# A change to a kernel

A Trainium2 kernel in raw Bass. Each change is traced through the code before it is run; then its result is given, and at the end why.

## The inputs

The reference program's inputs, by name, type and shape:

~~~text
x: float32 [128, 128, 256]
adj: float32 [128, 128]
L0_gnn_w_qkv: float32 [256, 768]
L0_gnn_w_proj: float32 [256, 256]
L0_gnn_b_proj: float32 [256]
L0_gnn_ln_gamma: float32 [256]
L0_gnn_ln_beta: float32 [256]
L1_gnn_Wq: float32 [256, 256]
L1_gnn_Wk: float32 [256, 256]
L1_gnn_Wv: float32 [256, 256]
L2_gnn_W: float32 [256, 256]
L2_gnn_a: float32 [512, 1]
L2_gnn_beta: float32 [1]
L3_gnn_weight: float32 [256, 256]
L3_gnn_bias: float32 [256]
~~~

## The kernel

This version passes the check below. Parts that the changes do not touch are left out, as marked.

~~~python
import numpy as np
import concourse.bass as bass
from concourse import mybir
from contextlib import ExitStack
def gnn_stack(nc, x, adj, adj_t, w_qkv, w_proj, b_proj, gamma, beta_ln, w_q, w_k, w_v_t,
              w_gat, a_gat, beta_gat, w_out, b_out, out):
    f32 = mybir.dt.float32
    f32r = mybir.dt.float32r
    bf16 = mybir.dt.bfloat16
    ALU = mybir.AluOpType
    ACT = mybir.ActivationFunctionType
    AX = mybir.AxisListType
    B, N, D = x.shape
    H = 8
    HD = D // H
    C = D // 128
    PAIRS = B // 2
    RG = 128 // HD
    HC = H // RG
    W33 = HD + 1
    SCALE = float(HD) ** -0.5
    EPS = 1e-5
    MASKED = -1e30
    STREAMS = 6
# ... lines 25 to 27 left out
    with ctx:
        def sb(name, shape, dt=f32):
            return ctx.enter_context(nc.sbuf_tensor(name, shape, dt))
        def sem(name):
            return ctx.enter_context(nc.semaphore(name))
        def parts(name, shape):
            return [sb(f"{name}_{part}", shape, f32r) for part in ("hi", "lo")]
# ... lines 35 to 45 left out
        w_proj_p = parts("w_proj", [128, C, D])
        w_v_p = parts("w_v", [128, C, D])
# ... lines 48 to 51 left out
        b_proj_bc = sb("b_proj_bc", [128, D])
# ... lines 53 to 57 left out
        ident_b = sb("ident_b", [128, 128], bf16)
        mask_b = sb("mask_b", [128, N], bf16)
        ones = sb("ones", [128, 1])
# ... lines 61 to 64 left out
        xb = sb("xb", [128, 2, 2, D])
        x1 = sb("x1", [128, 2, 2, D])
        x2 = sb("x2", [128, 2, 2, D])
        x3 = sb("x3", [128, 2, 2, D])
        x3b = sb("x3b", [128, 2, D])
        x4 = sb("x4", [128, 2, 2, D])
        NORMS = 5
        LN_O = 4
# ... lines 73 to 78 left out
        h_t = [parts(f"h_t{k}", [128, C, 2 * N]) for k in range(3)]
        h_t1_full = sb("h_t1_full", [128, C, 2 * N])
        q_t = sb("q_t", [128, HC, 2 * N])
        k_diag = sb("k_diag", [128, HC, RG, 2 * N])
        v0 = sb("v0", [128, 2, 2, H, W33])
        BC = 2 * HC
# ... lines 85 to 89 left out
        o_t = parts("o_t", [128, 2, C, N])
        o = sb("o", [128, 2, D])
        o_res = sb("o_res", [128, 2, D])
        o_gam = sb("o_gam", [128, 2, D])
        g_t = sb("g_t", [128, C, 2 * N])
        v1 = sb("v1", [128, 2, D])
        rel = sb("rel", [128, 2, N])
        rel_sq = sb("rel_sq", [128, 2, N])
        sum_sq = sb("sum_sq", [128, 2])
        inv_norm = sb("inv_norm", [128, 2])
# ... lines 100 to 105 left out
        e_mask = sb("e_mask", [128, 2, N])
        e_neg_max = sb("e_neg_max", [128, 2])
        att = sb("att", [128, 2, N])
        att_sum = sb("att_sum", [128, 2])
        att_inv = sb("att_inv", [128, 2])
        att_t = sb("att_t", [128, 2, N])
        u = sb("u", [128, 2, D])
        u_neg = sb("u_neg", [128, 2, D])
        u_exp = sb("u_exp", [128, 2, D])
        x2_neg = sb("x2_neg", [128, 2, D])
        h3 = sb("h3", [128, 2, D])
        y_t = parts("y_t", [128, C, 2 * N])
        mid = ctx.enter_context(nc.psum_tensor("mid", [128, BC, 512], f32))
        bank4 = ctx.enter_context(nc.psum_tensor("bank4", [128, 512], f32))
        bank5 = ctx.enter_context(nc.psum_tensor("bank5", [128, 512], f32))
        bank6 = ctx.enter_context(nc.psum_tensor("bank6", [128, 512], f32))
        bank7 = ctx.enter_context(nc.psum_tensor("bank7", [128, 512], f32))
# ... lines 123 to 132 left out
        z_ready = [sem(f"z_ready{k}") for k in range(3)]
        h_t_psum = [sem(f"h_t_psum{k}") for k in range(3)]
        h_hi_ready = [sem(f"h_hi_ready{k}") for k in range(3)]
        h_lo_ready = [sem(f"h_lo_ready{k}") for k in range(3)]
        xb_ready, h1_full_ready = sem("xb_ready"), sem("h1_full_ready")
        q_psum, k_psum, v0_psum = sem("q_psum"), sem("k_psum"), sem("v0_psum")
        q_ready, k_ready, v0_ready = sem("q_ready"), sem("k_ready"), sem("v0_ready")
        scores_psum, max_ready = sem("scores_psum"), sem("max_ready")
        probs_ready, probs_t_psum, probs_t_ready = sem("probs_ready"), sem("probs_t_psum"), sem("probs_t_ready")
        heads_psum, inv_sum_ready, o_heads_ready = sem("heads_psum"), sem("inv_sum_ready"), sem("o_heads_ready")
        o_t_psum, o_hi_ready, o_lo_ready = sem("o_t_psum"), sem("o_hi_ready"), sem("o_lo_ready")
        o_psum, o_ready = sem("o_psum"), sem("o_ready")
        o_res_ready, o_gam_ready, x1_ready = sem("o_res_ready"), sem("o_gam_ready"), sem("x1_ready")
        g_psum, g_ready, v1_psum, v1_ready = sem("g_psum"), sem("g_ready"), sem("v1_psum"), sem("v1_ready")
        rel_psum, rel_ready, rel_sq_ready = sem("rel_psum"), sem("rel_ready"), sem("rel_sq_ready")
        sum_sq_psum, sum_sq_ready, inv_norm_ready = sem("sum_sq_psum"), sem("sum_sq_ready"), sem("inv_norm_ready")
        rel_v_psum, x2_ready = sem("rel_v_psum"), sem("x2_ready")
        hw_psum, hw_ready, hw_beta_ready, s_ready = (
            sem("hw_psum"), sem("hw_ready"), sem("hw_beta_ready"), sem("s_ready"))
        s2_psum, e_sum_ready, e_leaky_ready, e_mask_ready, e_max_ready = (
            sem("s2_psum"), sem("e_sum_ready"), sem("e_leaky_ready"), sem("e_mask_ready"), sem("e_max_ready"))
        att_ready, att_inv_ready, att_t_psum, att_t_ready = (
            sem("att_ready"), sem("att_inv_ready"), sem("att_t_psum"), sem("att_t_ready"))
        att_h_psum, u_ready, u_neg_ready, u_exp_ready, x2_neg_ready, x3_ready, x3b_ready = (
            sem("att_h_psum"), sem("u_ready"), sem("u_neg_ready"), sem("u_exp_ready"),
            sem("x2_neg_ready"), sem("x3_ready"), sem("x3b_ready"))
        shift3_ready, h3_ready, y_t_psum, y_hi_ready, y_lo_ready, y_psum, x4_ready = (
            sem("shift3_ready"), sem("h3_ready"), sem("y_t_psum"), sem("y_hi_ready"), sem("y_lo_ready"),
            sem("y_psum"), sem("x4_ready"))
        block = ctx.enter_context(nc.Block())
        def done(p, n=1):
            return (p + 1) * n
        def wait_before(eng, s, p, n=1):
            if not isinstance(p, int) or p > 0:
                eng.wait_ge(s, p * n)
        def streams(t):
            return [0 <= t - s < PAIRS for s in range(STREAMS)]
        def run(eng, step):
            for t in range(STREAMS):
                step(t, t % 2, streams(t))
            with eng.Fori(STREAMS, PAIRS - 1, 2) as t:
                step(t, 0, [True] * STREAMS)
                step(t + 1, 1, [True] * STREAMS)
            for t in range(PAIRS, PAIRS + STREAMS - 1):
                step(t, t % 2, streams(t))
        def both(row):
            return row[:].unsqueeze(1).to_broadcast([128, 2, row.shape[-1]])
        CONSTS = [
# ... lines 181 to 196 left out
        ALL_CONSTS = 16 * len(CONSTS)
        SPLIT = [(w_qkv_sb, w_qkv_p), (w_proj_sb, w_proj_p), (w_v_sb, w_v_p), (w_gat_sb, w_gat_p),
                 (w_out_sb, w_out_p), (w_qk_sb, w_qk_p)]
        @block.sync
        def _(sp):
            for i in range(2):
                sp.dma_start(x0[:, i], x_pairs[i]).then_inc(x_in[i], 16)
            for dst, src in CONSTS:
                sp.dma_start(dst[:], src).then_inc(const_in, 16)
            def step(t, par, load, store):
                p1, p5 = t - 1, t - 5
                peeled = isinstance(t, int)
                if load:
                    sp.wait_ge(z_ready[0], done(p1))
                    sp.wait_ge(xb_ready, done(p1))
                    sp.dma_start(x0[:, 1 - par], x_pairs[p1 + 2] if peeled else x_pairs[bass.ds(p1 + 2, 1)][0])\
                      .then_inc(x_in[1 - par], 16)
                if store:
                    sp.wait_ge(x4_ready, done(p5))
                    sp.dma_start(out_pairs[p5] if peeled else out_pairs[bass.ds(p5, 1)][0],
                                 x4[:, 1 - par]).then_inc(x_out[1 - par], 16)
            for t in range(STREAMS):
                step(t, t % 2, t >= 1, t >= 5)
            with sp.Fori(STREAMS, PAIRS - 3, 2) as t:
                step(t, 0, True, True)
                step(t + 1, 1, True, True)
            for t in range(PAIRS - 2, PAIRS + STREAMS - 1):
                step(t, t % 2, t == PAIRS - 2, True)
            for i in range(2):
                sp.wait_ge(x_out[i], 16 * (PAIRS // 2))
        @block.tensor
        def _(pe):
            def product(dst, lhs_t, rhs, pick_l, pick_r):
                terms = [(c, a, b) for c in range(C) for a, b in ((0, 0), (0, 1), (1, 0))]
                for n, (c, a, b) in enumerate(terms):
                    last = pe.matmul(dst, pick_l(lhs_t[a], c), pick_r(rhs[b], c),
                                     start=n == 0, stop=n == len(terms) - 1)
                return last
            def transposes(dst, src, k):
                for b in range(2):
                    for c in range(C):
                        last = pe.transpose(dst[:, (c * 2 + b) * N:(c * 2 + b + 1) * N],
                                            src[:, b, c * 128:(c + 1) * 128], ident[:])
                last.then_inc(h_t_psum[k], 1)
            def rows(dst, h, w, w0, signal):
                for b in range(2):
                    last = product(dst[:, b * D:(b + 1) * D], h, w,
                                   lambda a, c: a[:, c, b * N:(b + 1) * N], lambda a, c: a[:, c, w0:w0 + D])
                last.then_inc(signal, 1)
            def columns(dst, w, w0, h, signal):
                for j in range(C):
                    last = product(dst[:, j * 2 * N:(j + 1) * 2 * N], w, h,
                                   lambda a, c: a[:, c, w0 + j * 128:w0 + (j + 1) * 128], lambda a, c: a[:, c])
                last.then_inc(signal, 1)
# ... lines 251 to 260 left out
            def step(t, par, on):
# ... lines 262 to 265 left out
                def transpose_probs(s):
                    pe.wait_ge(probs_ready, done(p2, BC) - (BC - 1 - s))
                    for r in range(RG):
                        last = pe.transpose(mid[:, s, r * N:(r + 1) * N], probs[:, s, r], ident[:])
                    last.then_inc(probs_t_psum, 1)
                def heads_times_values(b):
                    pe.wait_ge(probs_t_ready, done(p2, BC) - HC * (1 - b))
                    for h in range(H):
                        last = pe.matmul(mid[:, b, h * W33:(h + 1) * W33], probs_t[:, b * HC + h // RG, h % RG],
                                         v0[:, par, b, h], start=True, stop=True)
                    last.then_inc(heads_psum, 1)
                if middle:
                    pe.wait_ge(q_ready, done(p2))
                    pe.wait_ge(k_ready, done(p2))
                    wait_before(pe, o_heads_ready, p2)
                    for b in range(2):
                        for hc in range(HC):
                            s = b * HC + hc
                            if s == 2:
                                wait_before(pe, o_lo_ready, p2)
                            if s == 3:
                                wait_before(pe, o_ready, p2)
                            pe.matmul(mid[:, s], ident_b[:], mask_b[:].unsqueeze(1).to_broadcast([128, RG, N]),
                                      start=True, stop=False)
                            last = pe.matmul(mid[:, s], q_t[:, hc, b * N:(b + 1) * N],
                                             k_diag[:, hc, :, b * N:(b + 1) * N], start=False, stop=True)
                            if s % 2 == 1:
                                last.then_inc(scores_psum, 1)
                if front:
                    pe.wait_ge(h_hi_ready[0], done(p1))
                    pe.wait_ge(h_lo_ready[0], done(p1))
                    if on_before[3]:
                        wait_before(pe, x2_ready, p3, 2)
                    elif on_before[1]:
                        wait_before(pe, k_ready, p1)
                    columns(bank6, w_qkv_p, 0, h_t[0], q_psum)
                if gat:
                    pe.wait_ge(z_ready[2], done(p4))
                    wait_before(pe, u_ready, p4)
                    transposes(bank4, z[2], 2)
                if middle:
                    transpose_probs(0)
                if last_layer:
                    pe.wait_ge(h3_ready, done(p5))
                    if on_before[0]:
                        pe.wait_ge(h_lo_ready[0], done(p1))
                    else:
                        wait_before(pe, x4_ready, p5)
                    for c in range(C):
                        for b in range(2):
                            last = pe.matmul(bank7[:, (c * 2 + b) * N:(c * 2 + b + 1) * N],
                                             h3[:, b, c * 128:(c + 1) * 128], adj_t_sb[:], start=True, stop=True)
                    last.then_inc(y_t_psum, 1)
                if front:
                    pe.wait_ge(q_ready, done(p1))
                    rows(bank6, h_t[0], w_qkv_p, 2 * D, v0_psum)
                if gat:
                    pe.wait_ge(h_hi_ready[2], done(p4))
                    pe.wait_ge(h_lo_ready[2], done(p4))
                    rows(bank4, h_t[2], w_gat_p, 0, hw_psum)
                if middle:
                    transpose_probs(1)
                if relation:
                    pe.wait_ge(z_ready[1], done(p3))
                    wait_before(pe, sum_sq_ready, p3)
                    transposes(bank5, z[1], 1)
                if last_layer:
                    pe.wait_ge(y_hi_ready, done(p5))
                    pe.wait_ge(y_lo_ready, done(p5))
                    rows(bank7, y_t, w_out_p, 0, y_psum)
                if front:
                    pe.wait_ge(v0_ready, done(p1))
                    columns(bank6, w_qkv_p, D, h_t[0], k_psum)
                if gat:
# ... lines 340 to 342 left out
                        last = pe.transpose(bank4[:, 256 + b * N:256 + (b + 1) * N],
                                            s_sb[:, b, 1:2].to_broadcast([128, 128]), ident[:])
                    last.then_inc(s2_psum, 1)
                if middle:
                    transpose_probs(2)
                if relation:
                    pe.wait_ge(h_hi_ready[1], done(p3))
                    pe.wait_ge(h_lo_ready[1], done(p3))
                    columns(bank5, w_qk_p, 0, h_t[1], g_psum)
                if middle:
                    transpose_probs(3)
                if relation:
                    pe.wait_ge(g_ready, done(p3))
                    for b in range(2):
                        for c in range(C):
# ... lines 358 to 374 left out
                if relation:
                    if front:
                        pe.wait_ge(k_ready, done(p1))
                    elif on_before[3]:
                        wait_before(pe, x2_ready, p3, 2)
                    rows(bank6, h_t[1], w_v_p, 0, v1_psum)
                if middle:
                    pe.wait_ge(o_heads_ready, done(p2))
                    for b in range(2):
                        for c in range(C):
                            last = pe.transpose(mid[:, 2, (b * C + c) * N:(b * C + c + 1) * N],
                                                o_heads[:, b, c * 128:(c + 1) * 128], ident[:])
                    last.then_inc(o_t_psum, 1)
                if entry:
                    pe.wait_ge(z_ready[0], done(p0))
                    if last_layer:
                        pe.wait_ge(x4_ready, done(p5))
                    elif on_before[0]:
                        wait_before(pe, h_lo_ready[0], p0)
                    transposes(bank7, z[0], 0)
                if relation:
                    pe.wait_ge(v1_ready, done(p3))
                    pe.wait_ge(rel_ready, done(p3))
                    for b in range(2):
# ... lines 399 to 401 left out
                    for b in range(2):
                        last = pe.matmul(bank5[:, 256 + b:257 + b], rel_sq[:, b], ones[:], start=True, stop=True)
                    last.then_inc(sum_sq_psum, 1)
                if middle:
                    pe.wait_ge(o_hi_ready, done(p2))
                    pe.wait_ge(o_lo_ready, done(p2))
                    for b in range(2):
                        last = product(mid[:, 3, b * D:(b + 1) * D], o_t, w_proj_p,
                                       lambda a, c: a[:, b, c], lambda a, c: a[:, c])
                    last.then_inc(o_psum, 1)
            run(pe, step)
        @block.scalar
        def _(act):
# ... lines 415 to 420 left out
            def step(t, par, on):
                p0, p1, p2, p3, p4, p5 = [t - s for s in range(STREAMS)]
                entry, front, middle, relation, gat, last_layer = on
                def relu_hi(k, p, bank, users):
                    act.wait_ge(h_t_psum[k], done(p))
                    for psum in users:
                        wait_before(act, psum, p)
                    act.activation(h_t[k][0][:], bank[:], ACT.Relu).then_inc(h_hi_ready[k], 1)
                def exps(s):
                    if s % 2 == 0:
                        act.wait_ge(max_ready, done(p2, 2) - (1 - s // 2))
                    wait_before(act, probs_t_psum, p2, BC)
                    for r in range(RG):
                        last = act.activation(probs[:, s, r], mid[:, s, r * N:(r + 1) * N], ACT.Exp,
                                              bias=neg_max[:, s, r:r + 1])
                    last.then_inc(probs_ready, 1)
                def copy_probs_t(s):
                    act.wait_ge(probs_t_psum, done(p2, BC) - (BC - 1 - s))
                    wait_before(act, heads_psum, p2, 2)
                    act.activation(probs_t[:, s], mid[:, s], ACT.Copy).then_inc(probs_t_ready, 1)
# ... lines 441 to 443 left out
                    exps(1)
                if front:
                    act.wait_ge(q_psum, done(p1))
                    act.activation(q_t[:], bank6[:], ACT.Copy, scale=SCALE).then_inc(q_ready, 1)
                if gat:
                    relu_hi(2, p4, bank4, [hw_psum])
                if middle:
                    copy_probs_t(0)
                if last_layer:
                    act.wait_ge(y_t_psum, done(p5))
                    wait_before(act, y_psum, p5)
                    act.activation(y_t[0][:], bank7[:], ACT.Copy).then_inc(y_hi_ready, 1)
                if middle:
                    exps(2)
                if front:
                    act.wait_ge(v0_psum, done(p1))
                    act.activation(v0[:, 1 - par, :, :, 0:HD], bank6[:].rearrange("p (b h d) -> p b h d", b=2, h=H),
                                   ACT.Copy).then_inc(v0_ready, 1)
                if middle:
                    exps(3)
                if gat:
                    act.wait_ge(hw_psum, done(p4))
                    act.activation(hw[:], bank4[:], ACT.Copy).then_inc(hw_ready, 1)
                if gat:
                    act.activation(hw_beta[:], bank4[:], ACT.Identity, scale=beta_gat_bc[:]).then_inc(hw_beta_ready, 1)
                if middle:
                    copy_probs_t(1)
                if relation:
                    relu_hi(1, p3, bank5, [v1_psum])
                    wait_before(act, rel_psum, p3)
                    act.activation(h_t1_full[:], bank5[:], ACT.Relu).then_inc(h1_full_ready, 1)
                if gat:
                    act.wait_ge(s2_psum, done(p4))
                    for b in range(2):
                        act.activation(e_sum[:, b], bank4[:, 256 + b * N:256 + (b + 1) * N], ACT.Identity,
                                       bias=s_sb[:, b, 0:1]).then_inc(e_sum_ready, 1)
                if middle:
                    copy_probs_t(2)
                if relation:
                    act.wait_ge(g_psum, done(p3))
                    act.activation(g_t[:], bank5[:], ACT.Copy).then_inc(g_ready, 1)
# ... lines 485 to 489 left out
                                       accum_out=att_sum[:, b:b + 1]).then_inc(att_ready, 1)
                if middle:
                    copy_probs_t(3)
                if gat:
                    act.wait_ge(att_t_psum, done(p4))
                    act.activation(att_t[:], bank4[:, 0:2 * N], ACT.Copy).then_inc(att_t_ready, 1)
                if front:
                    act.wait_ge(k_psum, done(p1))
                    for r in range(RG):
                        at = slice(r * HD, (r + 1) * HD)
                        last = act.activation(k_diag[at, :, r, :], bank6[at, :].rearrange("p (h n) -> p h n", h=HC),
                                              ACT.Copy)
                    last.then_inc(k_ready, 1)
                if gat:
                    act.wait_ge(u_neg_ready, done(p4))
                    act.activation(u_exp[:], u_neg[:], ACT.Exp).then_inc(u_exp_ready, 1)
                if relation:
                    act.wait_ge(v1_psum, done(p3))
                    act.activation(v1[:], bank6[:], ACT.Copy).then_inc(v1_ready, 1)
                if middle:
                    act.wait_ge(o_t_psum, done(p2))
                    act.activation(o_t[0][:], mid[:, 2], ACT.Copy).then_inc(o_hi_ready, 1)
                if entry:
# ... lines 513 to 522 left out
        def _(dve):
# ... lines 524 to 530 left out
            def moments(k, p, src):
                wait_before(dve, ln_rstd[k], p)
                for b in range(2):
                    dve.bn_stats(stats[:, k, b], src[:, b]).then_inc(ln_stats[k], 1)
                dve.wait_ge(ln_stats[k], done(p, 2))
                dve.memset(turn[:], 0.0)
                for b in range(2):
                    dve.bn_aggr(mean_var[:, k, b], stats[:, k, b]).then_inc(ln_moments[k], 1)
            def normalize(k, p, dst, src, signal):
                dve.wait_ge(ln_rstd[k], done(p))
                for b in range(2):
                    last = dve.tensor_scalar(dst[:, b], src[:, b], mean_var[:, k, b, 0:1], rstd[:, k, b:b + 1],
                                             ALU.subtract, ALU.mult)
                last.then_inc(signal, 1)
            def relu_lo(k, p, bank):
                dve.wait_ge(h_hi_ready[k], done(p))
                dve.scalar_tensor_tensor(h_t[k][1][:].rearrange("p c n -> p (c n)"), bank[:], 0.0,
                                         h_t[k][0][:].rearrange("p c n -> p (c n)").bitcast(f32),
                                         ALU.max, ALU.subtract).then_inc(h_lo_ready[k], 1)
            def step(t, par, on):
                p0, p1, p2, p3, p4, p5 = [t - s for s in range(STREAMS)]
                entry, front, middle, relation, gat, last_layer = on
                def maxima(half):
                    dve.wait_ge(scores_psum, done(p2, 2) - (1 - half))
                    if half == 0:
                        wait_before(dve, probs_ready, p2, BC)
                    at = slice(2 * half, 2 * half + 2)
                    dve.tensor_reduce(neg_max[:, at], mid[:, at].rearrange("p s (r m) -> p s r m", m=N),
                                      op=ALU.max, axis=AX.X, negate=True).then_inc(max_ready, 1)
                if middle:
                    maxima(0)
                if gat:
                    wait_before(dve, h_t_psum[2], p4)
                    normalize(2, p4, z[2], x2[:, par], z_ready[2])
                if relation:
                    dve.wait_ge(ln_moments[LN_O], done(p3, 2))
                    for b in range(2):
                        last = dve.scalar_tensor_tensor(o_gam[:, b], o[:, b], mean_var[:, LN_O, b, 0:1], gamma_bc[:],
                                                        ALU.subtract, ALU.mult)
                    last.then_inc(o_gam_ready, 1)
                    dve.wait_ge(o_gam_ready, done(p3))
                    dve.wait_ge(ln_rstd[LN_O], done(p3))
                    dve.wait_ge(o_res_ready, done(p3))
                    for b in range(2):
                        dve.scalar_tensor_tensor(x1[:, 1 - par, b], o_gam[:, b], rstd[:, LN_O, b:b + 1], o_res[:, b],
                                                 ALU.mult, ALU.add).then_inc(x1_ready, 1)
                if middle:
                    maxima(1)
                if gat:
                    relu_lo(2, p4, bank4)
                if relation:
# ... lines 582 to 628 left out
                if gat:
# ... lines 630 to 635 left out
                    last.then_inc(u_ready, 1)
                    dve.wait_ge(u_ready, done(p4))
                    dve.tensor_scalar(u_neg[:], u[:], 0.0, None, ALU.min).then_inc(u_neg_ready, 1)
                    dve.wait_ge(u_exp_ready, done(p4))
                    dve.scalar_tensor_tensor(x2_neg[:], u_exp[:], -1.0, x2[:, par], ALU.add, ALU.add)\
                       .then_inc(x2_neg_ready, 1)
                    dve.wait_ge(x2_neg_ready, done(p4))
                    dve.scalar_tensor_tensor(x3[:, par], u[:], 0.0, x2_neg[:], ALU.max, ALU.add).then_inc(x3_ready, 1)
                if middle:
                    heads = mid[:, 0:2, 0:H * W33].rearrange("p b (h d) -> p b h d", h=H)
                    dve.wait_ge(heads_psum, done(p2, 2))
# ... lines 647 to 649 left out
                    dve.tensor_tensor(o_heads[:].rearrange("p b (h d) -> p b h d", h=H), heads[:, :, :, 0:HD],
                                      inv_sum[:].unsqueeze(3).to_broadcast([128, 2, H, HD]), ALU.mult)\
                       .then_inc(o_heads_ready, 1)
                    dve.wait_ge(o_hi_ready, done(p2))
                    wait_before(dve, o_psum, p2)
                    dve.tensor_tensor(o_t[1][:].rearrange("p b c n -> p (b c n)"), mid[:, 2],
                                      o_t[0][:].rearrange("p b c n -> p (b c n)").bitcast(f32), ALU.subtract)\
                       .then_inc(o_lo_ready, 1)
                if relation:
                    dve.wait_ge(sum_sq_psum, done(p3))
                    dve.tensor_copy(sum_sq[:], bank5[:, 256:258]).then_inc(sum_sq_ready, 1)
                if entry:
                    relu_lo(0, p0, bank7)
                if gat:
                    dve.wait_ge(x3_ready, done(p4))
                    moments(3, p4, x3[:, par])
                if relation:
                    dve.wait_ge(rel_v_psum, done(p3))
                    dve.wait_ge(inv_norm_ready, done(p3))
                    for b in range(2):
                        dve.scalar_tensor_tensor(x2[:, 1 - par, b], bank6[:, b * D:(b + 1) * D], inv_norm[:, b:b + 1],
                                                 x1[:, 1 - par, b], ALU.mult, ALU.add).then_inc(x2_ready, 1)
                if gat:
                    dve.wait_ge(ln_rstd[3], done(p4))
                    wait_before(dve, h3_ready, p4)
                    dve.scalar_tensor_tensor(shift3[:], mean_var[:, 3, :, 0], -1.0, rstd[:, 3], ALU.mult, ALU.mult)\
                       .then_inc(shift3_ready, 1)
                if middle:
                    dve.wait_ge(o_psum, done(p2))
                    wait_before(dve, o_res_ready, p2)
                    dve.tensor_tensor(o[:], mid[:, 3].rearrange("p (b d) -> p b d", b=2), both(b_proj_bc), ALU.add)\
                       .then_inc(o_ready, 1)
                if relation:
                    dve.wait_ge(x2_ready, done(p3, 2))
                    moments(2, p3, x2[:, 1 - par])
                if middle:
                    dve.wait_ge(o_ready, done(p2))
                    moments(LN_O, p2, o)
            run(dve, step)
        @block.gpsimd
        def _(pool):
# ... lines 691 to 703 left out
            def inverse_root(k, p, moments_done):
                pool.wait_ge(ln_moments[k], moments_done)
                pool.tensor_tensor(var_eps[:, k], mean_var[:, k, :, 1], eps[:], ALU.add).then_inc(ln_eps[k], 1)
                pool.wait_ge(ln_eps[k], done(p))
                pool.tensor_tensor(rstd[:, k], var_eps[:, k], minus_half[:], ALU.pow).then_inc(ln_rstd[k], 1)
            def step(t, par, on):
                p0, p1, p2, p3, p4, p5 = [t - s for s in range(STREAMS)]
                entry, front, middle, relation, gat, last_layer = on
                if front:
                    pool.wait_ge(x_in[1 - par], 8 * (p1 - (1 - par) + 2))
                    pool.tensor_tensor(xb[:, 1 - par], x0[:, 1 - par], both(beta_ln_bc), ALU.add).then_inc(xb_ready, 1)
                if relation:
                    wait_before(pool, z_ready[1], p3)
                    inverse_root(1, p3, done(p3, 2))
# ... lines 718 to 739 left out
                if gat:
                    wait_before(pool, h3_ready, p4)
                    inverse_root(3, p4, done(p4, 2))
                if middle:
                    wait_before(pool, x1_ready, p2, 2)
                    pool.wait_ge(o_ready, done(p2))
                    pool.wait_ge(xb_ready, done(p2))
                    pool.tensor_tensor(o_res[:], o[:], xb[:, par], ALU.add).then_inc(o_res_ready, 1)
                if relation:
                    wait_before(pool, z_ready[2], p3)
                    inverse_root(2, p3, done(p3, 2))
                if middle:
                    inverse_root(LN_O, p2, done(p2, 2))
            run(pool, step)
def kernel(**inputs):
    import concourse.bacc as bacc
    from concourse.bass_utils import run_bass_kernel_spmd
    def laid(a):
        return np.ascontiguousarray(np.asarray(a))
    arrays = {
        "x": laid(inputs["x"]),
        "adj": laid(inputs["adj"]),
        "adj_t": laid(np.asarray(inputs["adj"]).T),
        "w_qkv": laid(inputs["L0_gnn_w_qkv"]),
        "w_proj": laid(inputs["L0_gnn_w_proj"]),
        "b_proj": laid(inputs["L0_gnn_b_proj"]),
        "gamma": laid(inputs["L0_gnn_ln_gamma"]),
        "beta_ln": laid(inputs["L0_gnn_ln_beta"]),
        "w_q": laid(inputs["L1_gnn_Wq"]),
        "w_k": laid(inputs["L1_gnn_Wk"]),
        "w_v_t": laid(np.asarray(inputs["L1_gnn_Wv"]).T),
        "w_gat": laid(inputs["L2_gnn_W"]),
        "a_gat": laid(np.asarray(inputs["L2_gnn_a"]).reshape(2, -1)),
        "beta_gat": laid(inputs["L2_gnn_beta"]),
        "w_out": laid(inputs["L3_gnn_weight"]),
        "b_out": laid(inputs["L3_gnn_bias"]),
    }
    nc = bacc.Bacc("TRN2", target_bir_lowering=False, num_devices=1)
    args = [nc.dram_tensor(f"in_{k}", a.shape, mybir.dt.from_np(a.dtype), kind="ExternalInput").ap()
            for k, a in arrays.items()]
    out = nc.dram_tensor("out_x", arrays["x"].shape, mybir.dt.float32, kind="ExternalOutput").ap()
    order = ["x", "adj", "adj_t", "w_qkv", "w_proj", "b_proj", "gamma", "beta_ln", "w_q", "w_k", "w_v_t",
             "w_gat", "a_gat", "beta_gat", "w_out", "b_out"]
    at = dict(zip(arrays, args))
    gnn_stack(nc, *[at[k] for k in order], out)
    r = run_bass_kernel_spmd(nc, [{f"in_{k}": a for k, a in arrays.items()}], core_ids=[0])
    return r.results[0]["out_x"]
~~~

## The check

Each version is built for the chip and then run in the instruction-level simulator with its race detector on. The run must end, and the outputs must be finite and agree with the reference within bounds. A version can fail by a data race, a semaphore race, a deadlock, NaN or inf, wrong values, a read of memory that it has not written, or a refusal by the build. The simulator fills memory that was never written with NaN and refuses most reads of bytes that still belong to an earlier tile.

## Change 1, to the kernel above

~~~diff
--- before.py
+++ after.py
@@ -268,6 +268,14 @@
                     for r in range(RG):
                         last = pe.transpose(mid[:, s, r * N:(r + 1) * N], probs[:, s, r], ident[:])
                     last.then_inc(probs_t_psum, 1)
+                def scores(b):
+                    for hc in range(HC):
+                        s = b * HC + hc
+                        pe.matmul(mid[:, s], ident_b[:], mask_b[:].unsqueeze(1).to_broadcast([128, RG, N]),
+                                  start=True, stop=False)
+                        last = pe.matmul(mid[:, s], q_t[:, hc, b * N:(b + 1) * N],
+                                         k_diag[:, hc, :, b * N:(b + 1) * N], start=False, stop=True)
+                    last.then_inc(scores_psum, 1)
                 def heads_times_values(b):
                     pe.wait_ge(probs_t_ready, done(p2, BC) - HC * (1 - b))
                     for h in range(H):
@@ -278,19 +286,14 @@
                     pe.wait_ge(q_ready, done(p2))
                     pe.wait_ge(k_ready, done(p2))
                     wait_before(pe, o_heads_ready, p2)
-                    for b in range(2):
-                        for hc in range(HC):
-                            s = b * HC + hc
-                            if s == 2:
-                                wait_before(pe, o_lo_ready, p2)
-                            if s == 3:
-                                wait_before(pe, o_ready, p2)
-                            pe.matmul(mid[:, s], ident_b[:], mask_b[:].unsqueeze(1).to_broadcast([128, RG, N]),
-                                      start=True, stop=False)
-                            last = pe.matmul(mid[:, s], q_t[:, hc, b * N:(b + 1) * N],
-                                             k_diag[:, hc, :, b * N:(b + 1) * N], start=False, stop=True)
-                            if s % 2 == 1:
-                                last.then_inc(scores_psum, 1)
+                    scores(0)
+                if relation:
+                    pe.wait_ge(o_hi_ready, done(p3))
+                    pe.wait_ge(o_lo_ready, done(p3))
+                    for b in range(2):
+                        last = product(mid[:, 3, b * D:(b + 1) * D], o_t, w_proj_p,
+                                       lambda a, c: a[:, b, c], lambda a, c: a[:, c])
+                    last.then_inc(o_psum, 1)
                 if front:
                     pe.wait_ge(h_hi_ready[0], done(p1))
                     pe.wait_ge(h_lo_ready[0], done(p1))
@@ -299,6 +302,10 @@
                     elif on_before[1]:
                         wait_before(pe, k_ready, p1)
                     columns(bank6, w_qkv_p, 0, h_t[0], q_psum)
+                if middle:
+                    wait_before(pe, o_lo_ready, p2)
+                    wait_before(pe, o_ready, p2)
+                    scores(1)
                 if gat:
                     pe.wait_ge(z_ready[2], done(p4))
                     wait_before(pe, u_ready, p4)
@@ -309,6 +316,8 @@
                     pe.wait_ge(h3_ready, done(p5))
                     if on_before[0]:
                         pe.wait_ge(h_lo_ready[0], done(p1))
+                    elif on_before[3]:
+                        wait_before(pe, v1_ready, p3)
                     else:
                         wait_before(pe, x4_ready, p5)
                     for c in range(C):
@@ -316,6 +325,8 @@
                             last = pe.matmul(bank7[:, (c * 2 + b) * N:(c * 2 + b + 1) * N],
                                              h3[:, b, c * 128:(c + 1) * 128], adj_t_sb[:], start=True, stop=True)
                     last.then_inc(y_t_psum, 1)
+                if middle:
+                    transpose_probs(1)
                 if front:
                     pe.wait_ge(q_ready, done(p1))
                     rows(bank6, h_t[0], w_qkv_p, 2 * D, v0_psum)
@@ -323,8 +334,6 @@
                     pe.wait_ge(h_hi_ready[2], done(p4))
                     pe.wait_ge(h_lo_ready[2], done(p4))
                     rows(bank4, h_t[2], w_gat_p, 0, hw_psum)
-                if middle:
-                    transpose_probs(1)
                 if relation:
                     pe.wait_ge(z_ready[1], done(p3))
                     wait_before(pe, sum_sq_ready, p3)
@@ -333,6 +342,8 @@
                     pe.wait_ge(y_hi_ready, done(p5))
                     pe.wait_ge(y_lo_ready, done(p5))
                     rows(bank7, y_t, w_out_p, 0, y_psum)
+                if middle:
+                    transpose_probs(2)
                 if front:
                     pe.wait_ge(v0_ready, done(p1))
                     columns(bank6, w_qkv_p, D, h_t[0], k_psum)
@@ -343,14 +354,18 @@
                         last = pe.transpose(bank4[:, 256 + b * N:256 + (b + 1) * N],
                                             s_sb[:, b, 1:2].to_broadcast([128, 128]), ident[:])
                     last.then_inc(s2_psum, 1)
-                if middle:
-                    transpose_probs(2)
                 if relation:
                     pe.wait_ge(h_hi_ready[1], done(p3))
                     pe.wait_ge(h_lo_ready[1], done(p3))
                     columns(bank5, w_qk_p, 0, h_t[1], g_psum)
                 if middle:
                     transpose_probs(3)
+                if relation:
+                    if last_layer:
+                        pe.wait_ge(x4_ready, done(p5))
+                    elif entry or on_before[0]:
+                        pe.wait_ge(h_lo_ready[0], done(p1))
+                    rows(bank7, h_t[1], w_v_p, 0, v1_psum)
                 if relation:
                     pe.wait_ge(g_ready, done(p3))
                     for b in range(2):
@@ -377,7 +392,15 @@
                         pe.wait_ge(k_ready, done(p1))
                     elif on_before[3]:
                         wait_before(pe, x2_ready, p3, 2)
-                    rows(bank6, h_t[1], w_v_p, 0, v1_psum)
+                    pe.wait_ge(v1_ready, done(p3))
+                    pe.wait_ge(rel_ready, done(p3))
+                    for b in range(2):
+                        last = pe.matmul(bank6[:, b * D:(b + 1) * D], rel[:, b], v1[:, b], start=True, stop=True)
+                    last.then_inc(rel_v_psum, 1)
+                    pe.wait_ge(rel_sq_ready, done(p3))
+                    for b in range(2):
+                        last = pe.matmul(bank5[:, 256 + b:257 + b], rel_sq[:, b], ones[:], start=True, stop=True)
+                    last.then_inc(sum_sq_psum, 1)
                 if middle:
                     pe.wait_ge(o_heads_ready, done(p2))
                     for b in range(2):
@@ -387,28 +410,11 @@
                     last.then_inc(o_t_psum, 1)
                 if entry:
                     pe.wait_ge(z_ready[0], done(p0))
-                    if last_layer:
-                        pe.wait_ge(x4_ready, done(p5))
+                    if relation:
+                        pe.wait_ge(v1_ready, done(p3))
                     elif on_before[0]:
                         wait_before(pe, h_lo_ready[0], p0)
                     transposes(bank7, z[0], 0)
-                if relation:
-                    pe.wait_ge(v1_ready, done(p3))
-                    pe.wait_ge(rel_ready, done(p3))
-                    for b in range(2):
-                        last = pe.matmul(bank6[:, b * D:(b + 1) * D], rel[:, b], v1[:, b], start=True, stop=True)
-                    last.then_inc(rel_v_psum, 1)
-                    pe.wait_ge(rel_sq_ready, done(p3))
-                    for b in range(2):
-                        last = pe.matmul(bank5[:, 256 + b:257 + b], rel_sq[:, b], ones[:], start=True, stop=True)
-                    last.then_inc(sum_sq_psum, 1)
-                if middle:
-                    pe.wait_ge(o_hi_ready, done(p2))
-                    pe.wait_ge(o_lo_ready, done(p2))
-                    for b in range(2):
-                        last = product(mid[:, 3, b * D:(b + 1) * D], o_t, w_proj_p,
-                                       lambda a, c: a[:, b, c], lambda a, c: a[:, c])
-                    last.then_inc(o_psum, 1)
             run(pe, step)
         @block.scalar
         def _(act):
@@ -449,50 +455,36 @@
                     relu_hi(2, p4, bank4, [hw_psum])
                 if middle:
                     copy_probs_t(0)
+                if middle:
+                    exps(2)
                 if last_layer:
                     act.wait_ge(y_t_psum, done(p5))
                     wait_before(act, y_psum, p5)
                     act.activation(y_t[0][:], bank7[:], ACT.Copy).then_inc(y_hi_ready, 1)
                 if middle:
-                    exps(2)
+                    copy_probs_t(1)
+                if middle:
+                    exps(3)
                 if front:
                     act.wait_ge(v0_psum, done(p1))
                     act.activation(v0[:, 1 - par, :, :, 0:HD], bank6[:].rearrange("p (b h d) -> p b h d", b=2, h=H),
                                    ACT.Copy).then_inc(v0_ready, 1)
-                if middle:
-                    exps(3)
                 if gat:
                     act.wait_ge(hw_psum, done(p4))
                     act.activation(hw[:], bank4[:], ACT.Copy).then_inc(hw_ready, 1)
                 if gat:
                     act.activation(hw_beta[:], bank4[:], ACT.Identity, scale=beta_gat_bc[:]).then_inc(hw_beta_ready, 1)
-                if middle:
-                    copy_probs_t(1)
                 if relation:
                     relu_hi(1, p3, bank5, [v1_psum])
                     wait_before(act, rel_psum, p3)
                     act.activation(h_t1_full[:], bank5[:], ACT.Relu).then_inc(h1_full_ready, 1)
+                if middle:
+                    copy_probs_t(2)
                 if gat:
                     act.wait_ge(s2_psum, done(p4))
                     for b in range(2):
                         act.activation(e_sum[:, b], bank4[:, 256 + b * N:256 + (b + 1) * N], ACT.Identity,
                                        bias=s_sb[:, b, 0:1]).then_inc(e_sum_ready, 1)
-                if middle:
-                    copy_probs_t(2)
-                if relation:
-                    act.wait_ge(g_psum, done(p3))
-                    act.activation(g_t[:], bank5[:], ACT.Copy).then_inc(g_ready, 1)
-                if gat:
-                    act.wait_ge(e_max_ready, done(p4))
-                    wait_before(act, att_inv_ready, p4)
-                    for b in range(2):
-                        act.activation(att[:, b], e_mask[:, b], ACT.Exp, bias=e_neg_max[:, b:b + 1],
-                                       accum_out=att_sum[:, b:b + 1]).then_inc(att_ready, 1)
-                if middle:
-                    copy_probs_t(3)
-                if gat:
-                    act.wait_ge(att_t_psum, done(p4))
-                    act.activation(att_t[:], bank4[:, 0:2 * N], ACT.Copy).then_inc(att_t_ready, 1)
                 if front:
                     act.wait_ge(k_psum, done(p1))
                     for r in range(RG):
@@ -500,12 +492,26 @@
                         last = act.activation(k_diag[at, :, r, :], bank6[at, :].rearrange("p (h n) -> p h n", h=HC),
                                               ACT.Copy)
                     last.then_inc(k_ready, 1)
+                if relation:
+                    act.wait_ge(g_psum, done(p3))
+                    act.activation(g_t[:], bank5[:], ACT.Copy).then_inc(g_ready, 1)
+                if gat:
+                    act.wait_ge(e_max_ready, done(p4))
+                    wait_before(act, att_inv_ready, p4)
+                    for b in range(2):
+                        act.activation(att[:, b], e_mask[:, b], ACT.Exp, bias=e_neg_max[:, b:b + 1],
+                                       accum_out=att_sum[:, b:b + 1]).then_inc(att_ready, 1)
+                if middle:
+                    copy_probs_t(3)
+                if relation:
+                    act.wait_ge(v1_psum, done(p3))
+                    act.activation(v1[:], bank7[:], ACT.Copy).then_inc(v1_ready, 1)
+                if gat:
+                    act.wait_ge(att_t_psum, done(p4))
+                    act.activation(att_t[:], bank4[:, 0:2 * N], ACT.Copy).then_inc(att_t_ready, 1)
                 if gat:
                     act.wait_ge(u_neg_ready, done(p4))
                     act.activation(u_exp[:], u_neg[:], ACT.Exp).then_inc(u_exp_ready, 1)
-                if relation:
-                    act.wait_ge(v1_psum, done(p3))
-                    act.activation(v1[:], bank6[:], ACT.Copy).then_inc(v1_ready, 1)
                 if middle:
                     act.wait_ge(o_t_psum, done(p2))
                     act.activation(o_t[0][:], mid[:, 2], ACT.Copy).then_inc(o_hi_ready, 1)
@@ -559,23 +565,29 @@
                                       op=ALU.max, axis=AX.X, negate=True).then_inc(max_ready, 1)
                 if middle:
                     maxima(0)
-                if gat:
-                    wait_before(dve, h_t_psum[2], p4)
-                    normalize(2, p4, z[2], x2[:, par], z_ready[2])
+                if relation:
+                    dve.wait_ge(o_psum, done(p3))
+                    wait_before(dve, o_res_ready, p3)
+                    dve.tensor_tensor(o[:], mid[:, 3].rearrange("p (b d) -> p b d", b=2), both(b_proj_bc), ALU.add)\
+                       .then_inc(o_ready, 1)
+                if relation:
+                    dve.wait_ge(o_ready, done(p3))
+                    moments(LN_O, p3, o)
                 if relation:
                     dve.wait_ge(ln_moments[LN_O], done(p3, 2))
                     for b in range(2):
                         last = dve.scalar_tensor_tensor(o_gam[:, b], o[:, b], mean_var[:, LN_O, b, 0:1], gamma_bc[:],
                                                         ALU.subtract, ALU.mult)
                     last.then_inc(o_gam_ready, 1)
+                if middle:
+                    maxima(1)
+                if relation:
                     dve.wait_ge(o_gam_ready, done(p3))
                     dve.wait_ge(ln_rstd[LN_O], done(p3))
                     dve.wait_ge(o_res_ready, done(p3))
                     for b in range(2):
                         dve.scalar_tensor_tensor(x1[:, 1 - par, b], o_gam[:, b], rstd[:, LN_O, b:b + 1], o_res[:, b],
                                                  ALU.mult, ALU.add).then_inc(x1_ready, 1)
-                if middle:
-                    maxima(1)
                 if gat:
                     relu_lo(2, p4, bank4)
                 if relation:
@@ -636,11 +648,6 @@
                     last.then_inc(u_ready, 1)
                     dve.wait_ge(u_ready, done(p4))
                     dve.tensor_scalar(u_neg[:], u[:], 0.0, None, ALU.min).then_inc(u_neg_ready, 1)
-                    dve.wait_ge(u_exp_ready, done(p4))
-                    dve.scalar_tensor_tensor(x2_neg[:], u_exp[:], -1.0, x2[:, par], ALU.add, ALU.add)\
-                       .then_inc(x2_neg_ready, 1)
-                    dve.wait_ge(x2_neg_ready, done(p4))
-                    dve.scalar_tensor_tensor(x3[:, par], u[:], 0.0, x2_neg[:], ALU.max, ALU.add).then_inc(x3_ready, 1)
                 if middle:
                     heads = mid[:, 0:2, 0:H * W33].rearrange("p b (h d) -> p b h d", h=H)
                     dve.wait_ge(heads_psum, done(p2, 2))
@@ -650,41 +657,43 @@
                     dve.tensor_tensor(o_heads[:].rearrange("p b (h d) -> p b h d", h=H), heads[:, :, :, 0:HD],
                                       inv_sum[:].unsqueeze(3).to_broadcast([128, 2, H, HD]), ALU.mult)\
                        .then_inc(o_heads_ready, 1)
+                if gat:
+                    dve.wait_ge(u_exp_ready, done(p4))
+                    dve.scalar_tensor_tensor(x2_neg[:], u_exp[:], -1.0, x2[:, par], ALU.add, ALU.add)\
+                       .then_inc(x2_neg_ready, 1)
+                    dve.wait_ge(x2_neg_ready, done(p4))
+                    dve.scalar_tensor_tensor(x3[:, par], u[:], 0.0, x2_neg[:], ALU.max, ALU.add).then_inc(x3_ready, 1)
+                if relation:
+                    dve.wait_ge(sum_sq_psum, done(p3))
+                    dve.tensor_copy(sum_sq[:], bank5[:, 256:258]).then_inc(sum_sq_ready, 1)
+                if gat:
+                    dve.wait_ge(x3_ready, done(p4))
+                    moments(3, p4, x3[:, par])
+                if middle:
                     dve.wait_ge(o_hi_ready, done(p2))
                     wait_before(dve, o_psum, p2)
                     dve.tensor_tensor(o_t[1][:].rearrange("p b c n -> p (b c n)"), mid[:, 2],
                                       o_t[0][:].rearrange("p b c n -> p (b c n)").bitcast(f32), ALU.subtract)\
                        .then_inc(o_lo_ready, 1)
                 if relation:
-                    dve.wait_ge(sum_sq_psum, done(p3))
-                    dve.tensor_copy(sum_sq[:], bank5[:, 256:258]).then_inc(sum_sq_ready, 1)
+                    dve.wait_ge(rel_v_psum, done(p3))
+                    dve.wait_ge(inv_norm_ready, done(p3))
+                    for b in range(2):
+                        dve.scalar_tensor_tensor(x2[:, 1 - par, b], bank6[:, b * D:(b + 1) * D], inv_norm[:, b:b + 1],
+                                                 x1[:, 1 - par, b], ALU.mult, ALU.add).then_inc(x2_ready, 1)
+                if relation:
+                    dve.wait_ge(x2_ready, done(p3, 2))
+                    moments(2, p3, x2[:, 1 - par])
                 if entry:
                     relu_lo(0, p0, bank7)
-                if gat:
-                    dve.wait_ge(x3_ready, done(p4))
-                    moments(3, p4, x3[:, par])
-                if relation:
-                    dve.wait_ge(rel_v_psum, done(p3))
-                    dve.wait_ge(inv_norm_ready, done(p3))
-                    for b in range(2):
-                        dve.scalar_tensor_tensor(x2[:, 1 - par, b], bank6[:, b * D:(b + 1) * D], inv_norm[:, b:b + 1],
-                                                 x1[:, 1 - par, b], ALU.mult, ALU.add).then_inc(x2_ready, 1)
                 if gat:
                     dve.wait_ge(ln_rstd[3], done(p4))
                     wait_before(dve, h3_ready, p4)
                     dve.scalar_tensor_tensor(shift3[:], mean_var[:, 3, :, 0], -1.0, rstd[:, 3], ALU.mult, ALU.mult)\
                        .then_inc(shift3_ready, 1)
-                if middle:
-                    dve.wait_ge(o_psum, done(p2))
-                    wait_before(dve, o_res_ready, p2)
-                    dve.tensor_tensor(o[:], mid[:, 3].rearrange("p (b d) -> p b d", b=2), both(b_proj_bc), ALU.add)\
-                       .then_inc(o_ready, 1)
-                if relation:
-                    dve.wait_ge(x2_ready, done(p3, 2))
-                    moments(2, p3, x2[:, 1 - par])
-                if middle:
-                    dve.wait_ge(o_ready, done(p2))
-                    moments(LN_O, p2, o)
+                if relation:
+                    wait_before(dve, h_t_psum[2], p3)
+                    normalize(2, p3, z[2], x2[:, 1 - par], z_ready[2])
             run(dve, step)
         @block.gpsimd
         def _(pool):
@@ -709,6 +718,13 @@
             def step(t, par, on):
                 p0, p1, p2, p3, p4, p5 = [t - s for s in range(STREAMS)]
                 entry, front, middle, relation, gat, last_layer = on
+                if relation:
+                    inverse_root(LN_O, p3, done(p3, 2))
+                if relation:
+                    wait_before(pool, x1_ready, p3, 2)
+                    pool.wait_ge(o_ready, done(p3))
+                    pool.wait_ge(xb_ready, done(p3))
+                    pool.tensor_tensor(o_res[:], o[:], xb[:, 1 - par], ALU.add).then_inc(o_res_ready, 1)
                 if front:
                     pool.wait_ge(x_in[1 - par], 8 * (p1 - (1 - par) + 2))
                     pool.tensor_tensor(xb[:, 1 - par], x0[:, 1 - par], both(beta_ln_bc), ALU.add).then_inc(xb_ready, 1)
@@ -740,16 +756,9 @@
                 if gat:
                     wait_before(pool, h3_ready, p4)
                     inverse_root(3, p4, done(p4, 2))
-                if middle:
-                    wait_before(pool, x1_ready, p2, 2)
-                    pool.wait_ge(o_ready, done(p2))
-                    pool.wait_ge(xb_ready, done(p2))
-                    pool.tensor_tensor(o_res[:], o[:], xb[:, par], ALU.add).then_inc(o_res_ready, 1)
                 if relation:
                     wait_before(pool, z_ready[2], p3)
                     inverse_root(2, p3, done(p3, 2))
-                if middle:
-                    inverse_root(LN_O, p2, done(p2, 2))
             run(pool, step)
 def kernel(**inputs):
     import concourse.bacc as bacc
~~~

### Trace

1. Hunks in order.
- PE: the score loop becomes `scores(b)` (mid banks, q_t, k_diag, scores_psum). `scores(0)` stays first. The projection into mid[:, 3] moves to the next step under `relation`, and `scores(1)` now follows `columns(bank6, ..., q_psum)`.
- PE: the bank7 guard before y_t gains a `v1_ready` branch. `transpose_probs(1)` and `transpose_probs(2)` move up.
- PE: v1 goes to bank7. rel_v and sum_sq move before the o_heads transposes, and the entry guard becomes `v1_ready`.
- ACT: exps, copy_probs_t, v0, k_diag, g_t and v1 are reordered, and v1 is read from bank7.
- DVE: o and its moments move to the next step. x1, x3, o_lo, x2, relu_lo(0) and z[2] are reordered.
- Pool: LN_O's inverse root and o_res move to the start of the `relation` step, with xb[:, 1 - par].

2. mid[:, 3] for the moved projection. At step t=3 (p3=0, p2=1) PE waits `o_hi_ready` and `o_lo_ready` at 1, from step 2. The bank's last reader was `copy_probs_t(3)` of step 2. `heads_times_values(1)` waited `done(p2, BC)`, which covers that copy, before PE reached step 3. The bank is free.

3. `scores(1)` overwrites mid banks 2 and 3. It waits o_lo_ready >= p2, so at t=3 it waits for 1, which is pair 0's o_lo read of bank 2. DVE did that read after `dve.wait_ge(o_hi_ready, ...)`, so ACT's read is covered too. It waits o_ready >= 1, which DVE now raises within step 3 after `o_psum`. PE signals o_psum earlier in the same step, and DVE needs only maxima(0) before it, so there is no cycle. The PSUM side closes.

4. What else do the scores read? `q_t[:, hc, b * N:(b + 1) * N]` and `k_diag[:, hc, :, ...]`. Both are single buffers: `q_t = sb("q_t", [128, HC, 2 * N])` has no parity index.
- k_diag is rewritten by ACT after `act.wait_ge(k_psum, done(p1))`. PE raises k_psum after `scores(1)`, and the Trainium skill states that matmuls start and complete in program order. k_diag is safe.
- q_t is rewritten by ACT after `act.wait_ge(q_psum, done(p1))`. Is q_psum raised after the last score matmul, as before? No: `columns(bank6, w_qkv_p, 0, h_t[0], q_psum)` now stands before `scores(1)`.

5. The case t=2 by hand: p2=0, p1=1, with middle and front on. PE waits q_ready >= 1, issues scores(0) for pair 0 (scores_psum=1), then runs the q columns for pair 1 (q_psum=2). `wait_before` passes at p2=0, and scores(1) reads q_t[:, 0 and 1, N:2N], which must still be pair 0. On ACT, the q copy waits q_psum >= 2 and then writes all of q_t with pair 1.

6. Could an earlier ACT wait cover scores(1)? Before the q copy the printed code has `exps(1)`, which takes no max_ready wait because 1 % 2 is not 0. exps(0) would wait `done(p2, 2) - 1` = 1, raised by maxima(0), which needs only scores_psum >= 1, from scores(0). The other wait in exps is on probs_t_psum of earlier pairs. Lines 441 to 443 are left out, but the printed `exps` asks nothing about half 1. The waits seen never reach scores_psum = 2.

7. Does PE protect itself? Between the columns and scores(1) stand only the waits on o_lo_ready and o_ready, neither of which orders a later ACT write. PE's next `q_ready` wait, before the v0 rows, comes after scores(1). In a middle trip, such as t=6, waiting for o_ready can hold scores(1) back further while ACT is already released by q_psum. ACT's write and PE's read of q_t's second half stay unordered in every step with front and middle both on. This is a write-after-read race in SBUF. A late read would also mix pair p1's queries with pair p2's keys.

8. bank7. y_t at step t waits h_lo_ready[0] done(p1) when entry ran at t-1; in the drain it waits v1_ready >= p3, the read of t-1, at t=65 to 67, and x4_ready >= p5 at t=68. The v1 rows wait x4_ready done(p5), or at t=3 and 4 h_lo_ready[0] done(p1). The entry transposes wait v1_ready done(p3). These orders hold. DVE's place for x4 is left out, so whether the earlier x4 wait can close a cycle with rel_psum is not shown.

9. bank6. rel_v waits `k_ready` done(p1) when front is on. The next q columns wait x2_ready for p3, and v1 has left the bank. v1 in SBUF is rewritten only after v1_psum, which PE raises after the previous rel_v. Closed.

10. LN_O. Pool's rstd write now precedes its x1_ready wait. It first waits pair p3's bn_aggr, which DVE issues after the previous x1, and the Trainium skill calls the VectorE queue strict FIFO. By itself that does not promise visibility, but it concerns an older read whose DVE successors have signalled. This is a much weaker suspicion than q_t.

11. xb parity. p3 has the parity of p1, so `xb[:, 1 - par]` is right. Against the front add that rewrites it, o_res's read relies only on the same Pool queue, each core on its own partitions; no wait between them covers that read. z[2]: DVE waits h_t_psum[2] >= p3, the previous transposes, and PE waits z_ready[2] done(p4), already raised in the prior step. ACT's exps(2) needs scores(1) and maxima(1), neither of which depends on a later ACT item. No cycle shows.

12. Ranking: q_t is met at t=2, before any relation or bank7 work, and no printed wait orders ACT's write after scores(1). The race detector should flag the overlapping q_t accesses there, ahead of any comparison of values. The forecast is a data race on q_t.

Verdict before the run: it fails with a data race (chance of passing: 4 in 100).

### Result

The version failed with a data race.

~~~text
RaceCondition: Single-core race (core 0)
WRITE(q_t) without proper synchronization with prior op READ(q_t) which is PE instruction #66, but this WRITE is only synchronized with PE instructions through #64.
Prior Instruction I-232 :  PE Matmult out=[dt.float32@mid_set+1024:[[2048, 128], [1, 512]]] in=[dt.float32@k_diag_set+128:[[2048, 128], [256, 4], [1, 128]], dt.float32@q_t_set+128:[[512, 128], [1, 128]]] start_tensor_calc=False stop_tensor_calc=True tile_size=(128, 128) tile_position=(0, 0) 
Current Instruction I-1934 : ACT Activation wait:S[q_psum]>=2 out=[dt.float32@q_t_set:[[512, 128], [1, 512]]] in=[dt.float32@bank6_set:[[512, 128], [1, 512]], 0, 0.1767766952966369, 0] func=ActivationFunctionType.Copy  update:S[q_ready]++1
~~~

## Why change 1 failed

Another version passed the same check. Against the failing version:

~~~diff
--- before.py
+++ after.py
@@ -450,6 +450,8 @@
                     exps(1)
                 if front:
                     act.wait_ge(q_psum, done(p1))
+                    if middle:
+                        act.wait_ge(scores_psum, done(p2, 2))
                     act.activation(q_t[:], bank6[:], ACT.Copy, scale=SCALE).then_inc(q_ready, 1)
                 if gat:
                     relu_hi(2, p4, bank4, [hw_psum])
@@ -719,14 +721,16 @@
                 p0, p1, p2, p3, p4, p5 = [t - s for s in range(STREAMS)]
                 entry, front, middle, relation, gat, last_layer = on
                 if relation:
-                    inverse_root(LN_O, p3, done(p3, 2))
-                if relation:
                     wait_before(pool, x1_ready, p3, 2)
                     pool.wait_ge(o_ready, done(p3))
                     pool.wait_ge(xb_ready, done(p3))
                     pool.tensor_tensor(o_res[:], o[:], xb[:, 1 - par], ALU.add).then_inc(o_res_ready, 1)
+                if relation:
+                    inverse_root(LN_O, p3, done(p3, 2))
                 if front:
                     pool.wait_ge(x_in[1 - par], 8 * (p1 - (1 - par) + 2))
+                    if relation:
+                        pool.wait_ge(o_res_ready, done(p3))
                     pool.tensor_tensor(xb[:, 1 - par], x0[:, 1 - par], both(beta_ln_bc), ALU.add).then_inc(xb_ready, 1)
                 if relation:
                     wait_before(pool, z_ready[1], p3)
~~~

The decisive rule comes from the code: `q_t` is one buffer without a parity index, so the next pair's copy must follow every score matmul that reads it. The message reports a write that breaks this rule. The change puts `columns(bank6, w_qkv_p, 0, h_t[0], q_psum)` before `scores(1)`.

At t=2, the columns raise `q_psum` to 2. ACT's `act.wait_ge(q_psum, done(p1))` then passes and the copy rewrites all of `q_t`. I-232 is the matmul for s=2: output offset 1024 is bank 2, and `q_t_set+128` is hc=0, b=1. It is PE #66, while the write is ordered only through #64. In the passing kernel, all four score matmuls preceded the q columns, so `q_psum` covered them.

The repair adds `act.wait_ge(scores_psum, done(p2, 2))`, which is 2 at t=2. The last matmul of `scores(1)` raises that value, and the Trainium skill says matmuls complete in program order. This cures the reported race. The passing version also moves `inverse_root(LN_O, ...)` behind `o_res` and makes Pool wait for `o_res_ready` before it rewrites `xb`; neither line touches `q_t`.

A chip could be harmed, depending on timing: the skill says engines run in parallel unless a semaphore orders them. From t=3, `scores(1)` also waits for `o_ready`, while ACT can already overwrite `q_t`. Pair p2's keys would then meet pair p1's queries (not run).

The trace in hindsight. The forecast was right, by the right cause. Steps 4 and 5 decided it, and step 6 showed that ACT's printed waits reach only `scores_psum` 1 at t=2; the message confirms the pair and `q_psum` at 2.

One clause of step 12 is false: `q_t` is not met before any bank7 work, since `transposes(bank7, z[0], 0)` already runs at t=0 and t=1. The new v1 use of bank7 comes later, from t=3. The forecast does not depend on this.

Step 6 left lines 441 to 443 unseen, and the message settles that they give no cover. Step 8 left x4's place open; the failing run stopped at `q_t` and does not settle it, but the passing version keeps the same bank7 and x4 order and ran to its end, so that order closes no cycle there. Step 10's `rstd` suspicion and step 11's reliance on the "same Pool queue" for `xb` are not settled by this message either, and the passing version changes both places, so its pass does not clear them.

To carry over. When consumers of a single buffer are split around the matmul group whose semaphore releases its next writer, check that the signal still follows the last read. If it does not, look for another wait in the writer that covers the later half.
